# A change to a kernel

A Trainium2 kernel in raw Bass. Each change is traced through the code before it is run; then its result is given, and at the end why.

## The inputs

The reference program's inputs, by name, type and shape:

~~~text
x: float32 [32, 32, 512]
ctx_1024: float32 [32, 257, 512]
L0_xattn_Wq: float32 [512, 512]
L0_xattn_bq: float32 [512]
L0_xattn_Wk: float32 [512, 512]
L0_xattn_bk: float32 [512]
L0_xattn_Wv: float32 [512, 512]
L0_xattn_bv: float32 [512]
L0_xattn_Wo: float32 [512, 512]
L0_xattn_bo: float32 [512]
L0_xattn_raw_thresholds: float32 [16, 1, 1]
L0_attn_Wq: float32 [2, 8, 512, 64]
L0_attn_Wk: float32 [2, 8, 512, 64]
L0_attn_Wv: float32 [2, 8, 512, 64]
L0_attn_Wg: float32 [2, 512, 512]
L0_attn_Wo: float32 [2, 512, 512]
L0_attn_gn_scale: float32 [2, 512]
L0_attn_gn_bias: float32 [2, 512]
L0_attn_ln1_scale: float32 [2, 512]
L0_attn_ln1_bias: float32 [2, 512]
L0_attn_ln2_scale: float32 [2, 512]
L0_attn_ln2_bias: float32 [2, 512]
L0_attn_ffn_w1: float32 [2, 512, 2048]
L0_attn_ffn_w2: float32 [2, 2048, 512]
L0_ffn_router_w: float32 [8, 512]
L0_ffn_w_gate: float32 [8, 1024, 512]
L0_ffn_w_up: float32 [8, 1024, 512]
L0_ffn_w_down: float32 [8, 512, 1024]
~~~

## The kernel

This version passes the check below. Parts that the changes do not touch are left out, as marked.

~~~python
from contextlib import ExitStack
import numpy as np
import concourse.bass as bass
from concourse import mybir
F32 = mybir.dt.float32
F32R = mybir.dt.float32r
I32 = mybir.dt.int32
U32 = mybir.dt.uint32
ALU = mybir.AluOpType
ACT = mybir.ActivationFunctionType
AX = mybir.AxisListType
P = 128
D = 512
DC = D // P
# ... lines 15 to 39 left out
def wait_alone(eng, semaphore, value):
    value = eng.compute_val(value)
    eng.wait_ge(semaphore, 1)
    eng.wait_ge(semaphore, value)
def products(nc, out, terms, lhs, rhs):
    steps = [(t, a, b) for t in terms for a, b in PARTS]
    for n, (t, a, b) in enumerate(steps):
        last = nc.tensor.matmul(out, lhs(t, a), rhs(t, b), start=n == 0, stop=n == len(steps) - 1)
    return last
def build(nc, a, out, dbg=None):
    with ExitStack() as whole:
# ... lines 51 to 63 left out
        bank = [whole.enter_context(nc.psum_tensor(f"bank{i}", [P, 512], F32)) for i in range(8)]
# ... lines 65 to 70 left out
        A = keep("A", [P, NT, D])
        if dbg != "x1":
            xg = nc.dram_tensor("xg", (SLOTS, D), F32).ap()
            yg = nc.dram_tensor("yg", (SLOTS, D), F32).ap()
            retention_layers(nc, a, whole, holder, sem, bank, X, A, ident, vec, mhalf, xg)
            end_phase()
            if dbg is None or dbg == "x3":
                mixture(nc, a, out, whole, holder, sem, bank, X, A, ident, mhalf, xg, yg)
                return
            done = sem("dbg_done")
            with nc.Block() as block:
                @block.sync
                def _(sp):
                    sp.dma_start(out.rearrange("(t p) d -> p t d", p=P), A[:, :, :]).then_inc(done, 16)
# ... lines 85 to 94 left out
def cross_attention(nc, a, whole, holder, sem, bank, X, ident, vec, mhalf):
    def col(name, c=0):
        return vec[:, VEC[name] + c:VEC[name] + c + 1]
    with ExitStack() as phase:
# ... lines 99 to 107 left out
        with ExitStack() as inner:
# ... lines 109 to 126 left out
            w_hi, w_lo, cl_hi, cl_lo = sem("w_hi"), sem("w_lo"), sem("cl_hi"), sem("cl_lo")
# ... lines 128 to 131 left out
            with nc.Block() as block:
                @block.sync
                def _(sp):
# ... lines 135 to 147 left out
                    sp.wait_ge(w_lo, 1)
# ... lines 149 to 157 left out
                def _(dve):
# ... lines 159 to 165 left out
                    nc.vector.tensor_scalar(veps[:, :], mv[:, :, 1], 1e-5, None, ALU.add).then_inc(veps_ok, 1)
                    dve.wait_ge(w_hi, 1)
                    nc.vector.tensor_tensor(wq[:, 1, :, :], raw[0][:, :, :], r(wq[:, 0, :, :]), ALU.subtract).then_inc(w_lo, 1)
                    dve.wait_ge(rstd_ok, 1)
                    def turned_lo(t):
                        dve.wait_ge(xT_hi, t + 1)
                        nc.vector.tensor_tensor(xT[:, 1, :, t * P:(t + 1) * P], bank[t % 2][:, :].rearrange("p (c n) -> p c n", c=DC),
                                                r(xT[:, 0, :, t * P:(t + 1) * P]), ALU.subtract).then_inc(xT_lo, 1)
                    for t in range(NT):
# ... lines 175 to 178 left out
                        if t >= 1:
                            turned_lo(t - 1)
                    turned_lo(NT - 1)
                    for i in (1, 2):
                        dve.wait_ge(w_hi, i + 1)
                        nc.vector.tensor_tensor(weights[i][1][:, 1, :, :], raw[i][:, :, :], r(weights[i][1][:, 0, :, :]), ALU.subtract).then_inc(w_lo, 1)
# ... lines 185 to 187 left out
                        for n in range(4 * i - 4, 4 * i):
# ... lines 189 to 191 left out
                            nc.vector.scalar_tensor_tensor(qT[:, 1, dc, half * 512:(half + 1) * 512], bank[2 + n % 2][:, :], col("bq", dc),
                                                           r(hi), ALU.add, ALU.subtract).then_inc(q_lo, 1)
                    dve.wait_ge(w_hi, 4)
                    nc.vector.tensor_tensor(wo[:, 1, :, :], raw[0][:, :, :], r(wo[:, 0, :, :]), ALU.subtract).then_inc(w_lo, 1)
# ... lines 196 to 203 left out
                    nc.vector.tensor_tensor(th[:, 4, :], th[:, 1, :], th[:, 3, :], ALU.add).then_inc(th_dve, 1)
# ... lines 205 to 235 left out
                def _(pe):
# ... lines 237 to 245 left out
                    pe.wait_ge(w_lo, 1)
                    pe.wait_ge(xT_lo, NT)
                    for n in range(8):
# ... lines 249 to 251 left out
                        products(nc, bank[2 + n % 2][:, :], range(DC), lambda c, h: wq[:, h, c, dc * P:(dc + 1) * P],
                                 lambda c, h: xT[:, h, c, half * 512:(half + 1) * 512]).then_inc(q_ps, 1)
                    pe.wait_ge(w_lo, 2)
                    pe.wait_ge(cl_lo, 1)
                    products(nc, bank[4][:, :], range(DC), lambda c, h: cl[:, h, c, :], lambda c, h: wv[:, h, c, :]).then_inc(vl_ps, 1)
        with ExitStack() as inner:
# ... lines 258 to 288 left out
            with nc.Block() as block:
# ... lines 290 to 305 left out
                def _(pool):
# ... lines 307 to 326 left out
                    def body(it, first, last):
                        for k in range(BPT):
                            b = BPT * it + k
                            if not (first and k == 0):
# ... lines 331 to 333 left out
                            if not (last and k == BPT - 1):
                                if not (first and k == 0):
                                    pool.wait_ge(v_ps, 2 * b)
                                context_lo(it, k + 1, b + 1)
                            if k == 2 and not first:
                                add_bias(it - 1)
                    def add_bias(t):
                        pool.wait_ge(x1_sum, t + 1)
                        xt = X[:, bass.ds(t, 1), :].rearrange("p o d -> p (o d)")
                        nc.gpsimd.tensor_tensor(xt, xt, bo_bc[:, :], ALU.add).then_inc(x1_ok, 1)
# ... lines 344 to 351 left out
                def _(act):
# ... lines 353 to 368 left out
                    def body(it, first, last):
                        for k in range(BPT):
                            b = BPT * it + k
                            begin = first and k == 0
                            if not begin:
# ... lines 374 to 376 left out
                            for dc in range(DC):
                                act.wait_ge(k_ps, DC * b + dc + 1)
                                nc.scalar.activation(kT[:, 0, dc, :], bank[dc % 2][:, 0:SKE], ACT.Identity, bias=col("bk", dc)).then_inc(k_hi, 1)
                                if dc == 0 and not begin:
                                    exps(b - 1, (2, 3))
                            if not begin:
# ... lines 383 to 388 left out
                            if k == 0 and not first:
# ... lines 390 to 399 left out
                def _(dve):
# ... lines 401 to 408 left out
                    def turned_lo(b):
                        for kt in range(2):
                            dve.wait_ge(pT_hi, 3 * b + kt + 1)
                            nc.vector.tensor_tensor(pT[:, 1, kt, :, :], bank[4 + kt][:, :].rearrange("p (c n) -> p c n", c=DC),
                                                    r(pT[:, 0, kt, :, :]), ALU.subtract).then_inc(pT_lo, 1)
                        dve.wait_ge(pT_hi, 3 * b + 3)
                        nc.vector.tensor_tensor(pTl[:, 1, :, :], bank[6][0:32, :].rearrange("p (c n) -> p c n", c=DC),
                                                r(pTl[:, 0, :, :]), ALU.subtract).then_inc(pT_lo, 1)
# ... lines 417 to 421 left out
                    def heads(k, b):
                        dve.wait_ge(pv_ps, b + 1)
                        for g in range(HPC):
                            rows = slice(g * XD, (g + 1) * XD)
                            nc.vector.tensor_tensor(oT[rows, :, k * S:(k + 1) * S],
                                                    bank[7][rows, :].rearrange("p (c n) -> p c n", c=DC)[:, :, g * S:(g + 1) * S],
                                                    vec[rows, VEC["bv"]:VEC["bv"] + DC].unsqueeze(2).broadcast_to([XD, DC, S]),
                                                    ALU.add).then_inc(oT_ok, 1)
# ... lines 430 to 443 left out
                    def add_x(t):
                        dve.wait_ge(o_ps, t + 1)
                        xt = X[:, bass.ds(t, 1), :].rearrange("p o d -> p (o d)")
                        nc.vector.tensor_tensor(xt, bank[7][:, :], xt, ALU.add).then_inc(x1_sum, 1)
                    def body(it, first):
                        for k in range(BPT):
                            b = BPT * it + k
                            begin = first and k == 0
                            for dc in range(DC):
                                dve.wait_ge(k_hi, DC * b + dc + 1)
                                nc.vector.scalar_tensor_tensor(kT[:, 1, dc, :], bank[dc % 2][:, 0:SKE], col("bk", dc), r(kT[:, 0, dc, :]),
                                                               ALU.add, ALU.subtract).then_inc(k_lo, 1)
                                if not begin and dc == 0:
                                    weigh(b - 1, (0, 1))
                                if not begin and dc == 1:
                                    weigh(b - 1, (2, 3))
                                    reciprocal(b - 1)
                            if k == 1 and not first:
                                add_x(it - 1)
                            if not begin:
                                turned_lo(b - 1)
                            for kt in range(2):
                                dve.wait_ge(v_hi, 2 * b + kt + 1)
                                nc.vector.tensor_tensor(v[k % 2][:, 1, kt, :], bank[kt][:, :], r(v[k % 2][:, 0, kt, :]), ALU.subtract).then_inc(v_lo, 1)
                                if kt == 0 and not begin:
# ... lines 469 to 471 left out
                            if k == 0 and not first:
# ... lines 473 to 478 left out
                    turned_lo(NB - 1)
# ... lines 480 to 483 left out
                def _(pe):
                    def turn(b):
                        pe.wait_ge(pn_ok, b + 1)
                        for kt in range(2):
                            for c in range(DC):
                                last = nc.tensor.transpose(bank[4 + kt][:, c * P:(c + 1) * P], pr[:, c, kt * P:(kt + 1) * P], ident[:, :])
                            last.then_inc(p_turned, 1)
                        pe.wait_ge(plast_ok, b + 1)
                        for c in range(DC):
                            last = nc.tensor.transpose(bank[6][0:32, c * P:(c + 1) * P], plast[:, c, :], ident[:, :])
                        last.then_inc(p_turned, 1)
                    def attend(k, b, t_sum):
# ... lines 496 to 498 left out
                        for c in range(DC):
# ... lines 500 to 502 left out
                            last = products(nc, bank[7][:, cols], range(3), lambda s, h: steps[s][0](h), lambda s, h: steps[s][1](h))
                        last.then_inc(pv_ps, 1)
                    def score(b, cs, begin):
                        for c in cs:
                            pe.wait_ge(k_lo, DC * b + c + 1)
                            if not (begin and c < 2):
# ... lines 509 to 511 left out
                            products(nc, bank[2 + c % 2][:, 0:SKE], range(1), lambda _, h: qbd[:, h, c, :],
                                     lambda _, h: kT[:, h, c, :]).then_inc(s_ps, 1)
                    def project(t):
                        pe.wait_ge(oT_lo, t + 1)
                        products(nc, bank[7][:, :], range(DC), lambda c, h: oT_hl[:, h, c, :], lambda c, h: wo[:, h, c, :]).then_inc(o_ps, 1)
                    def body(it, first):
                        for k in range(BPT):
                            b = BPT * it + k
                            begin = first and k == 0
                            pe.wait_ge(ctx_lo, b + 1)
                            for dc in range(DC):
                                if dc < 2 and not begin:
# ... lines 524 to 526 left out
                                products(nc, bank[dc % 2][:, 0:SKE], range(DC), lambda c, h: wk[:, h, c, dc * P:(dc + 1) * P],
                                         lambda c, h: ctx[k % 2][:, h, c, :]).then_inc(k_ps, 1)
                            if k == 1 and not first:
                                project(it - 1)
                            if not begin:
                                turn(b - 1)
                            for kt in range(2):
                                pe.wait_ge(k_lo, DC * b + 3 + kt)
                                products(nc, bank[kt][:, :], range(DC), lambda c, h: ctx[k % 2][:, h, c, kt * P:(kt + 1) * P],
                                         lambda c, h: wv[:, h, c, :]).then_inc(v_ps, 1)
                                if kt == 0 and not begin:
                                    if not (first and k == 1):
                                        pe.wait_ge(oT_ok, HPC * (b - 1))
                                    attend(k - 1, b - 1, it if k == 1 and not first else None)
                                score(b, (2 * kt, 2 * kt + 1), begin)
# ... lines 542 to 544 left out
                    turn(NB - 1)
# ... lines 546 to 548 left out
def retention_layers(nc, a, whole, holder, sem, bank, X, A, ident, vec, mhalf, xg):
    with ExitStack() as phase:
# ... lines 551 to 581 left out
        yT = sba("yT", [P, 2, DC, P], F32R)
# ... lines 583 to 591 left out
        names = """zero_ok zeroed tab_in gn_in w_hi w_lo a0_ok st_ok ag_ok ve_ok rs_ok xh_ok x_turned xf_ok xn_hi xn_lo
            q_ps k_ps v_ps g_ps rc_ok qk_ok qk_turned qkT_hi qkT_lo v_hi v_lo sw_ok sws_ok s_ps pf_ok p_hi p_lo o_ps
            gst_ok gmv_ok gve_ok grs_ok cen_ok hn_ok ya_ok y_ok y_turned yT_hi yT_lo wo_ps res_ok
# ... lines 595 to 599 left out
        def tile_of(tensor, t):
            if isinstance(t, int):
                return tensor[:, t, :]
            return tensor[:, bass.ds(t, 1), :].rearrange("p o d -> p (o d)")
        def pairs(eng, body):
            body(0, True, False)
            with eng.Fori(1, NT // 2 - 1) as it:
                body(it, False, False)
            body(NT // 2 - 1, False, True)
        halves = [slice(0, 32), slice(32, 64)]
        def split_halves(ap):
            return ap.rearrange("p (h two e) -> p h two e", two=2, e=E // 2)
        with nc.Block() as block:
            @block.sync
            def _(sp):
                sp.dma_start(rot[:, :, :], a["rot"]).then_inc(m["tab_in"], 16)
                sp.dma_start(decay[:, :, :, :], a["decay"]).then_inc(m["tab_in"], 16)
                with sp.Fori(0, L) as layer:
                    sp.wait_ge(m["ffn_ok"], 8 * layer + 1)
                    sp.dma_start(gn_bc[:, :, :], a["gn"][bass.ds(layer, 1), :, :, :].rearrange("o p k d -> p (o k) d")).then_inc(m["gn_in"], 16)
                    sp.dma_start(lnv[:, :, :, :], a["lnv"][bass.ds(layer, 1), :, :].rearrange("o p n -> p (o n)")).then_inc(m["gn_in"], 16)
                    for j in range(10):
                        if j >= 2:
# ... lines 623 to 629 stand in the diff
                            for k in range(FS):
                                n = 32 * layer + 16 * half + FS * it + k
                                sp.wait_ge(m["f_hi"], n + 1)
                                sp.wait_ge(m["f_lo"], n + 1)
                                sp.dma_start(fraw[k][:, :], a["wf"][bass.ds(layer, 1), bass.ds(FS * it + k, 1), :, :].rearrange("o q p n -> p (o q n)")).then_inc(f_in[k], 16)
            @block.gpsimd
            def _(pool):
                nc.gpsimd.memset(zero[:, :], 0.0).then_inc(m["zero_ok"], 1)
                pool.wait_ge(m["zero_ok"], 1)
                pool.dma_start(xg.rearrange("(n p) d -> p n d", p=P), zero[:, :].unsqueeze(1).broadcast_to([P, SLOTS // P, D])).then_inc(m["zeroed"], 16)
                def root(src, dst, n, ok, value, done):
                    pool.wait_ge(ok, value)
                    nc.gpsimd.tensor_tensor(dst, src, mhalf[:, 0:n], ALU.pow).then_inc(done, 1)
                root(veps[:, :], rstd[:, :], NT, m["ln0_ve"], 1, m["ln0_rs"])
                with pool.Fori(0, L) as layer:
                    n0 = 8 * layer
                    def combine(n, j):
                        pool.wait_ge(m["rc_ok"], 4 * n + 2 * j + 2)
                        c4, s4, o4 = (split_halves(z[:, j, :]) for z in (rc, rs, qk))
                        nc.gpsimd.tensor_tensor(o4[:, :, 0, :], c4[:, :, 0, :], s4[:, :, 1, :], ALU.subtract).then_inc(m["qk_ok"], 1)
                        nc.gpsimd.tensor_tensor(o4[:, :, 1, :], c4[:, :, 1, :], s4[:, :, 0, :], ALU.add).then_inc(m["qk_ok"], 1)
                    def norm_root(n):
                        root(veps[:, 0:1], rstd[:, 0:1], 1, m["ve_ok"], n + 1, m["rs_ok"])
                    norm_root(n0)
                    pool.wait_ge(m["gn_in"], 32 * layer + 32)
                    def body(it, first, last):
                        for k in range(2):
                            n = n0 + 2 * it + k
                            begin, end = first and k == 0, last and k == 1
                            combine(n, 0)
                            combine(n, 1)
                            if not begin:
                                root(gve[:, :], grs[:, :], H, m["gve_ok"], n, m["grs_ok"])
                                pool.wait_ge(m["ya_ok"], n)
                                pool.wait_ge(m["y_ok"], n)
# ... lines 665 to 673 left out
                    root(gve[:, :], grs[:, :], H, m["gve_ok"], n0 + 8, m["grs_ok"])
                    root(veps[:, :], rstd[:, :], NT, m["ve2_ok"], layer + 1, m["rs2_ok"])
                pool.wait_ge(m["zeroed"], 16)
            @block.scalar
            def _(act):
                for _ in range(FS):
                    act.sem_inc(m["f_hi"], 1)
                    act.sem_inc(m["down_ps"], 1)
                with act.Fori(0, L) as layer:
                    n0 = 8 * layer
                    def weights_hi(j):
                        act.wait_ge(w_in[j % 2], 80 * layer + 16 * (j // 2) + 16)
# ... lines 686 to 690 left out
                                                 bias=lnv[:, name, 1, c:c + 1]).then_inc(done, 1)
                    def norm_hi(n, k):
                        scale_columns(n, 0, bank[7], m["x_turned"], n + 1, m["xf_ok"])
                        act.wait_ge(m["xf_ok"], DC * (n + 1))
                        nc.scalar.activation(xn[k][:, 0, :, :], xf[:, :, :], ACT.Copy).then_inc(m["xn_hi"], 1)
                    weights_hi(0)
                    act.wait_ge(m["gn_in"], 32 * layer + 32)
                    norm_hi(n0, 0)
                    def turned_hi(dst, bk):
                        return nc.scalar.activation(dst, bk[:, :].rearrange("p (c n) -> p c n", c=DC), ACT.Copy)
                    def body(it, first, last):
                        for k in range(2):
                            n = n0 + 2 * it + k
                            begin, end = first and k == 0, last and k == 1
                            if begin:
                                for j in range(1, 10):
                                    weights_hi(j)
                            act.wait_ge(m["v_ps"], n + 1)
                            nc.scalar.activation(vv[:, 0, :], bank[2][:, :], ACT.Copy).then_inc(m["v_hi"], 1)
                            act.wait_ge(m["g_ps"], n + 1)
# ... lines 711 to 724 stand in the diff
                    pairs(act, body)
                    act.wait_ge(m["y_turned"], n0 + 8)
                    turned_hi(yT[:, 0, :, :], bank[6]).then_inc(m["yT_hi"], 1)
                    def weights2_hi(k, n):
                        act.wait_ge(m["down_ps"], n + 1)
                        act.wait_ge(f_in[k], 16 // FS * (n - k) + 16)
                        nc.scalar.activation(fw[k][:, 0, :], fraw[k][:, :], ACT.Copy).then_inc(m["f_hi"], 1)
                    act.wait_ge(m["wo_ps"], n0 + 8)
                    for t in range(NT):
                        n = n0 + t
                        if t >= 1:
                            act.wait_ge(m["x2_lo"], n)
                        scale_columns(n, 1, bank[t], m["x2_turned"], n + 1, m["xf2_ok"])
                        act.wait_ge(m["xf2_ok"], DC * (n + 1))
                        nc.scalar.activation(x2T[:, 0, :, t * P:(t + 1) * P], xf[:, :, :], ACT.Copy).then_inc(m["x2_hi"], 1)
                        if t in (1, 2):
                            weights2_hi(t - 1, 32 * layer + t - 1)
                    def hidden_hi(k, n):
                        act.wait_ge(m["up_ps"], n + 1)
                        nc.scalar.activation(hh[k % 2][:, 0, :], bank[k % 2][:, :], ACT.Gelu_apprx_tanh).then_inc(m["h_hi"], 1)
                        nc.scalar.activation(hf32[k % 2][:, :], bank[k % 2][:, :], ACT.Gelu_apprx_tanh).then_inc(m["h_ok"], 1)
                    with act.Fori(0, 2 * FC // FS - 1) as it:
                        for k in range(FS):
                            n = 2 * FC * layer + FS * it + k
                            hidden_hi(k, n)
                            weights2_hi((k + 2) % FS, n + 2)
                    for k in range(FS):
                        n = 2 * FC * layer + 2 * FC - FS + k
                        hidden_hi(k, n)
                        if k < 2:
                            weights2_hi(k + 2, n + 2)
            @block.vector
            def _(dve):
                for t in range(NT):
                    nc.vector.bn_stats(stats[:, t, :], X[:, t, :]).then_inc(m["ln0_st"], 1)
                for t in range(NT):
                    dve.wait_ge(m["ln0_st"], t + 1)
                    nc.vector.bn_aggr(mv[:, t, :], stats[:, t, :]).then_inc(m["ln0_ag"], 1)
                dve.wait_ge(m["ln0_ag"], NT)
                nc.vector.tensor_scalar(veps[:, :], mv[:, :, 1], 1e-5, None, ALU.add).then_inc(m["ln0_ve"], 1)
                dve.wait_ge(m["ln0_rs"], 1)
                for t in range(NT):
# ... lines 767 to 772 stand in the diff
                with dve.Fori(0, L) as layer:
                    n0 = 8 * layer
                    def weights_lo(j):
                        dve.wait_ge(m["w_hi"], 10 * layer + j + 1)
                        cols = slice(j * 256, (j + 1) * 256)
                        nc.vector.tensor_tensor(wa[:, 1, :, cols], wraw[j % 2][:, :, :], r(wa[:, 0, :, cols]), ALU.subtract).then_inc(m["w_lo"], 1)
                    def norm_stats(n, t):
                        nc.vector.bn_stats(stats[:, 0, :], tile_of(A, t)).then_inc(m["st_ok"], 1)
                        wait_alone(dve, m["st_ok"], n + 1)
                        nc.vector.bn_aggr(mv[:, 0, :], stats[:, 0, :]).then_inc(m["ag_ok"], 1)
                        dve.wait_ge(m["ag_ok"], n + 1)
                        nc.vector.tensor_scalar(veps[:, 0:1], mv[:, 0, 1:2], 1e-6, None, ALU.add).then_inc(m["ve_ok"], 1)
                    def norm_apply(n, t):
                        dve.wait_ge(m["rs_ok"], n + 1)
                        nc.vector.tensor_scalar(xh[0][:, :], tile_of(A, t), mv[:, 0, 0:1], rstd[:, 0:1], ALU.subtract, ALU.mult).then_inc(m["xh_ok"], 1)
                    def norm_lo(n, k):
                        dve.wait_ge(m["xn_hi"], n + 1)
                        nc.vector.tensor_tensor(xn[k][:, 1, :, :], xf[:, :, :], r(xn[k][:, 0, :, :]), ALU.subtract).then_inc(m["xn_lo"], 1)
                    norm_stats(n0, 0)
                    norm_apply(n0, 0)
                    weights_lo(0)
                    norm_lo(n0, 0)
                    def rotate(n, j):
                        dve.wait_ge(m["q_ps" if j == 0 else "k_ps"], n + 1)
                        src = bank[j][:, :].rearrange("p (g e) -> p g e", e=E // 2)
                        for z, w in ((rc, 2 * j), (rs, 2 * j + 1)):
                            nc.vector.tensor_tensor(z[:, j, :].rearrange("p (g e) -> p g e", e=E // 2), src,
                                                    rot[:, w:w + 1, :].broadcast_to([P, 2 * H, E // 2]), ALU.mult).then_inc(m["rc_ok"], 1)
                    def group_norm(n):
                        dve.wait_ge(m["o_ps"], n)
                        for h in range(H):
                            nc.vector.bn_stats(gst[:, h, :], bank[7][:, h * E:(h + 1) * E]).then_inc(m["gst_ok"], 1)
                        wait_alone(dve, m["gst_ok"], H * n)
                        for h in range(H):
                            nc.vector.bn_aggr(gmv[:, h, :], gst[:, h, :]).then_inc(m["gmv_ok"], 1)
                        dve.wait_ge(m["gmv_ok"], H * n)
                        nc.vector.tensor_scalar(gve[:, :], gmv[:, :, 1], 1e-6, None, ALU.add).then_inc(m["gve_ok"], 1)
                        heads = lambda z: z.rearrange("p (h e) -> p h e", e=E)
                        nc.vector.tensor_tensor(heads(y[:, :]), heads(bank[7][:, :]), gmv[:, :, 0:1].broadcast_to([P, H, E]), ALU.subtract).then_inc(m["cen_ok"], 1)
                        dve.wait_ge(m["grs_ok"], n)
                        dve.wait_ge(m["cen_ok"], n)
                        nc.vector.tensor_tensor(heads(y[:, :]), heads(y[:, :]), grs[:, :].unsqueeze(2).broadcast_to([P, H, E]), ALU.mult).then_inc(m["hn_ok"], 1)
                        dve.wait_ge(m["sws_ok"], 2 * n)
                        dve.wait_ge(m["hn_ok"], n)
                        nc.vector.tensor_tensor(y[:, :], y[:, :], sws[:, 0, :], ALU.mult).then_inc(m["ya_ok"], 1)
                        dve.wait_ge(m["ya_ok"], n)
                        nc.vector.tensor_tensor(y[:, :], y[:, :], sws[:, 1, :], ALU.add).then_inc(m["y_ok"], 1)
                    def turned_lo(dst, bk, hi):
# ... lines 821 to 827 stand in the diff
                            n = n0 + t
                            begin, end = first and k == 0, last and k == 1
                            if begin:
                                for j in range(1, 4):
                                    weights_lo(j)
                            rotate(n, 0)
                            rotate(n, 1)
                            if begin:
                                for j in range(4, 10):
                                    weights_lo(j)
                            if not begin:
                                group_norm(n)
                            dve.wait_ge(m["v_hi"], n + 1)
# ... lines 841 to 849 stand in the diff
                                dve.wait_ge(m["qkT_hi"], 2 * n + j + 1)
# ... lines 851 to 858 stand in the diff
                            for j in range(2):
                                nc.vector.tensor_tensor(pf[:, j, :, :], bank[2 + j][:, :].rearrange("p (c n) -> p c n", c=DC),
# ... lines 861 to 870 stand in the diff
                    for t in range(NT):
                        nc.vector.bn_aggr(mv[:, t, :], stats[:, t, :]).then_inc(m["ag2_ok"], 1)
                    dve.wait_ge(m["ag2_ok"], n0 + 8)
                    nc.vector.tensor_scalar(veps[:, :], mv[:, :, 1], 1e-6, None, ALU.add).then_inc(m["ve2_ok"], 1)
                    dve.wait_ge(m["rs2_ok"], layer + 1)
                    def weights2_lo(k, n):
                        dve.wait_ge(m["f_hi"], n + FS + 1)
                        nc.vector.tensor_tensor(fw[k][:, 1, :], fraw[k][:, :], r(fw[k][:, 0, :]), ALU.subtract).then_inc(m["f_lo"], 1)
                    def norm2_lo(t):
                        dve.wait_ge(m["x2_hi"], n0 + t + 1)
                        cols = slice(t * P, (t + 1) * P)
                        nc.vector.tensor_tensor(x2T[:, 1, :, cols], xf[:, :, :], r(x2T[:, 0, :, cols]), ALU.subtract).then_inc(m["x2_lo"], 1)
                    for t in range(NT):
                        if t >= 2:
                            dve.wait_ge(m["x2_turned"], n0 + t - 1)
                        if t in (3, 4):
                            weights2_lo(t - 3, 2 * FC * layer + t - 3)
                        nc.vector.tensor_scalar(xh[t % 2][:, :], A[:, t, :], mv[:, t, 0:1], rstd[:, t:t + 1], ALU.subtract, ALU.mult).then_inc(m["xh2_ok"], 1)
                        if t >= 1:
                            norm2_lo(t - 1)
# ... lines 891 to 897 left out
                    for half in range(2):
                        b = 2 * FC * layer + FC * half
# ... lines 900 to 904 left out
                        for j in range(4):
                            nc.vector.tensor_tensor(A[:, 4 * half + j, :], bank[4 + j][:, :], A[:, 4 * half + j, :], ALU.add).then_inc(m["ffn_ok"], 1)
                    dve.wait_ge(m["ffn_ok"], n0 + 9)
            @block.tensor
            def _(pe):
                with pe.Fori(0, L) as layer:
                    n0 = 8 * layer
                    def turn(src, bk):
                        for c in range(DC):
                            last = nc.tensor.transpose(bk[:, c * P:(c + 1) * P], src[:, c * P:(c + 1) * P], ident[:, :])
                        return last
                    def project(which, bk, k):
                        return products(nc, bk[:, :], range(DC), lambda c, h: xn[k][:, h, c, :],
                                        lambda c, h: wa[:, h, c, which * D:(which + 1) * D])
                    def apply_scores(n):
                        pe.wait_ge(m["p_lo"], 2 * n)
                        pe.wait_ge(m["v_lo"], n)
                        for h in range(H):
                            last = products(nc, bank[7][:, h * E:(h + 1) * E], range(1), lambda _, i: p_hl[:, i, h % 2, h // 2, :],
                                            lambda _, i: vv[:, i, h * E:(h + 1) * E])
# ... lines 925 to 931 stand in the diff
                    def body(it, first, last):
                        for k in range(2):
                            n = n0 + 2 * it + k
                            begin, end = first and k == 0, last and k == 1
# ... lines 936 to 943 stand in the diff
                            else:
                                pe.wait_ge(m["rc_ok"], 4 * n)
                            project(1, bank[1], k).then_inc(m["k_ps"], 1)
                            if not begin:
                                apply_scores(n)
                                pe.wait_ge(m["pf_ok"], 2 * n)
                            else:
                                pe.wait_ge(m["w_lo"], 10 * layer + 6)
                            project(2, bank[2], k).then_inc(m["v_ps"], 1)
# ... lines 953 to 973 stand in the diff
                            for h in range(H):
                                rows = slice((h % 2) * E, (h % 2 + 1) * E)
                                c = h // 2
                                last_mm = products(nc, bank[2 + h % 2][:, c * P:(c + 1) * P], range(1), lambda _, i: qkT[rows, 1, i, c, :],
                                                   lambda _, i: qkT[rows, 0, i, c, :])
# ... lines 979 to 987 stand in the diff
                        turn(xh[t % 2], bank[t]).then_inc(m["x2_turned"], 1)
                    def up(n, k, half):
                        pe.wait_ge(m["f_lo"], n + FS + 1)
                        products(nc, bank[k % 2][:, :], range(DC), lambda c, h: fw[k][:, h, c * P:(c + 1) * P],
                                 lambda c, h: x2T[:, h, c, half * 512:(half + 1) * 512]).then_inc(m["up_ps"], 1)
                    def down(n, k, start, stop):
                        pe.wait_ge(m["h_lo"], n + 1)
                        for j in range(4):
                            for i, (x, w) in enumerate(PARTS):
                                last = nc.tensor.matmul(bank[4 + j][:, :], hh[k % 2][:, x, j * P:(j + 1) * P], fw[k][:, w, D:2 * D],
                                                        start=start and i == 0, stop=stop and i == 2)
                        last.then_inc(m["down_ps"], 1)
                    def chunks(n, half, begin=False, end=False):
                        for k in range(FS):
                            if not (end and k == FS - 1):
                                up(n + k + 1, (k + 1) % FS, half)
                            elif half == 0:
                                up(n + k + 1, 0, 1)
                            if begin and k == 0:
                                pe.wait_ge(m["x2_lo"], n0 + NT) if half == 0 else pe.wait_ge(m["ffn_ok"], n0 + 4 + 1)
                            down(n + k, k, begin and k == 0, end and k == FS - 1)
                    wait_alone(pe, m["x2_lo"], n0 + 4)
                    for half in range(2):
                        b = 2 * FC * layer + FC * half
                        if half == 0:
                            up(b, 0, 0)
                        chunks(b, half, begin=True)
# ... lines 1015 to 1017 left out
def mixture(nc, a, out, whole, holder, sem, bank, X, A, ident, mhalf, xg, yg):
    with ExitStack() as phase:
# ... lines 1020 to 1023 left out
        with ExitStack() as inner:
# ... lines 1025 to 1060 left out
            with nc.Block() as block:
# ... lines 1062 to 1066 left out
                def _(pool):
# ... lines 1068 to 1070 left out
                    for t in range(NT):
                        for k in range(2):
                            nc.gpsimd.indirect_dma_start(out=xg[:, :], out_offset=bass.IndirectOffsetOnAxis(ap=slot[:, k, t:t + 1], axis=0),
                                                         in_=A[:, t, :], in_offset=None).then_inc(m["scattered"], 16)
# ... lines 1075 to 1087 left out
                def _(dve):
                    for t in range(NT):
                        nc.vector.tensor_tensor(X[:, t, :], X[:, t, :], A[:, t, :], ALU.add).then_inc(m["x2_ok"], 1)
# ... lines 1091 to 1097 left out
                    nc.vector.tensor_scalar(veps[:, :], mv[:, :, 1], 1e-5, None, ALU.add).then_inc(m["ve_ok"], 1)
# ... lines 1099 to 1105 left out
                    for t in range(NT):
                        nc.vector.tensor_scalar(A[:, t, :], X[:, t, :], mv[:, t, 0:1], rstd[:, t:t + 1], ALU.subtract, ALU.mult).then_inc(m["xh_ok"], 1)
# ... lines 1108 to 1129 left out
                    nc.vector.tensor_tensor(both[:, :, :], hot[:, 0, :, :], hot[:, 1, :, :], ALU.add).then_inc(m["both_ok"], 1)
                    dve.wait_ge(m["odds_ok"], 1)
                    link(nc.vector.tensor_scalar(sum1[:, :], odds[:, :], 1.0, None, ALU.add))
# ... lines 1133 to 1137 left out
                    for t in range(NT):
                        link(nc.vector.tensor_tensor(cum[:, t + 1, :], cum[:, t, :], cnt[:, 1, t, :], ALU.add))
                    link(nc.vector.tensor_scalar(groups[:, 0, :], cum[:, NT, :], 0.0, None, ALU.is_gt))
                    for j in range(1, TOK // GT):
                        link(nc.vector.scalar_tensor_tensor(groups[:, j, :], cum[:, NT, :], float(j * GT), groups[:, j - 1, :], ALU.is_gt, ALU.add))
                    per_expert = groups[:, TOK // GT - 1, :]
                    link(nc.vector.tensor_tensor(tri[:, :, :], before, per_expert.unsqueeze(1).broadcast_to([P, NE, NE]), ALU.mult))
                    link(nc.vector.tensor_reduce(gs[:, 0, :], tri[:, :, :], AX.X, ALU.add))
                    link(nc.vector.tensor_tensor(gs[:, 1, :], gs[:, 0, :], per_expert, ALU.add))
                    link(nc.vector.tensor_scalar(gs[:, 2, :], gs[:, 0, :], float(GT), None, ALU.mult))
                    link(nc.vector.tensor_tensor(where[:, 0, :, :], cnt[:, 0, :, :], cum[:, 0:NT, :], ALU.add))
                    link(nc.vector.tensor_tensor(where[:, 1, :, :], where[:, 0, :, :], gs[:, 2, :].unsqueeze(1).broadcast_to([P, NT, NE]), ALU.add))
                    for k in range(2):
                        link(nc.vector.tensor_tensor(picked[:, k, :, :], hot[:, k, :, :], where[:, 1, :, :], ALU.mult))
                    link(nc.vector.tensor_reduce(slotf[:, :, :], picked[:, :, :, :], AX.X, ALU.add))
# ... lines 1153 to 1155 left out
                    link(nc.vector.tensor_reduce(gsum[:, :], ge[:, :, :], AX.X, ALU.add))
# ... lines 1157 to 1159 left out
                def _(pe):
                    def score(t):
                        pe.wait_ge(m["lo"], t + 1)
                        products(nc, bank[2][:, t * NE:(t + 1) * NE], range(DC), lambda c, h: xr[t % 2][:, h, c, :],
                                 lambda c, h: rw_hl[:, h, c, :]).then_inc(m["logit_ps"], 1)
                    pe.wait_ge(m["rw_lo"], 1)
                    for t in range(NT):
# ... lines 1167 to 1169 left out
                        for c in range(DC):
                            last = nc.tensor.transpose(bank[t % 2][:, c * P:(c + 1) * P], A[:, t, c * P:(c + 1) * P], ident[:, :])
# ... lines 1172 to 1180 left out
        with ExitStack() as inner:
# ... lines 1182 to 1190 left out
            names = """x_in x_turned x_hi x_lo w_hi w_lo step_ps si_ok hid_ok h_turned h_hi h_lo y_ok y_out""".split()
# ... lines 1192 to 1207 left out
            with nc.Block() as block:
                @block.sync
                def _(sp):
                    x_v = xg.rearrange("(g t p) d -> g p t d", p=P, t=2)
                    def load(g, pos, expert):
                        n = slot_before(g, pos)
                        if n is not None:
                            sp.wait_ge(m["w_hi"], n)
                            sp.wait_ge(m["w_lo"], n)
# ... lines 1217 to 1220 left out
                    def body(g, first):
                        expert = sp.value_load(group_expert[0:1, bass.ds(g, 1)], min_val=0, max_val=NE - 1)
                        load(g, G0, expert)
                        if not first:
# ... lines 1225 to 1238 left out
                def _(act):
# ... lines 1240 to 1264 left out
                    def store(g, n, first):
                        act.wait_ge(m["step_ps"], n)
                        if not first:
                            act.wait_ge(m["y_out"], 16 * g)
                        for t in range(2):
                            nc.scalar.activation(yb[:, t, :], bank[4 + t][:, :], ACT.Copy).then_inc(m["y_ok"], 1)
                        act.wait_ge(m["y_ok"], 2 * g + 2)
                        act.dma_start(y_v[bass.ds(g, 1), :, :, :].rearrange("o p t d -> p (o t) d"), yb[:, :, :]).then_inc(m["y_out"], 16)
                    def body(g, first, second=False):
                        if not first:
# ... lines 1275 to 1278 left out
                        if not first:
# ... lines 1280 to 1303 left out
                def _(dve):
                    def split_lo(g, pos):
                        dve.wait_ge(m["w_hi"], count(g, pos))
                        nc.vector.tensor_tensor(w[pos % 3][:, 1, :, :], raw[pos % 3][:, :, :], r(w[pos % 3][:, 0, :, :]), ALU.subtract).then_inc(m["w_lo"], 1)
# ... lines 1308 to 1322 left out
                    def body(g, first):
                        if not first:
# ... lines 1325 to 1348 left out
                def _(pe):
                    def wide(g, pos, banks):
                        pe.wait_ge(m["w_lo"], count(g, pos))
                        for t in range(2):
                            last = products(nc, bank[banks + t][:, :], range(DC), lambda c, h: xT[:, h, t, c, :], lambda c, h: w[pos % 3][:, h, c, :])
                        last.then_inc(m["step_ps"], 1)
                    def down(n, pos, j):
                        pe.wait_ge(m["w_lo"], n)
# ... lines 1357 to 1375 left out
                    def body(g, first, last=False):
                        pe.wait_ge(m["x_lo"], 2 * g + 2)
                        wide(g, G0, 0)
                        if not first:
# ... lines 1380 to 1389 left out
                        if not first:
                            pe.wait_ge(m["y_ok"], 2 * g)
# ... lines 1392 to 1403 left out
        with ExitStack() as inner:
# ... lines 1405 to 1408 left out
            with nc.Block() as block:
# ... lines 1410 to 1416 left out
                def _(dve):
                    for t in range(NT):
                        dve.wait_ge(got[t], 32)
                        nc.vector.scalar_tensor_tensor(X[:, t, :], rows[:, t, 0, :], gate[:, 0, t:t + 1], X[:, t, :], ALU.mult, ALU.add).then_inc(part, 1)
                        dve.wait_ge(part, t + 1)
                        nc.vector.scalar_tensor_tensor(X[:, t, :], rows[:, t, 1, :], gate[:, 1, t:t + 1], X[:, t, :], ALU.mult, ALU.add).then_inc(summed, 1)
# ... lines 1423 to 1461 left out
    vecs.append(np.repeat(thr.reshape(DC, HPC), XD, axis=1).T)
# ... lines 1463 to 1504 left out
~~~

## The check

Each version is built for the chip and then run in the instruction-level simulator with its race detector on. The run must end, and the outputs must be finite and agree with the reference within bounds. A version can fail by a data race, a semaphore race, a deadlock, NaN or inf, wrong values, a read of memory that it has not written, or a refusal by the build. The simulator fills memory that was never written with NaN and refuses most reads of bytes that still belong to an earlier tile.

## Change 1, to the kernel above

~~~diff
--- before.py
+++ after.py
@@ -623,7 +623,7 @@
                             sp.wait_ge(m["w_hi"], 10 * layer + j - 1)
                             sp.wait_ge(m["w_lo"], 10 * layer + j - 1)
                         sp.dma_start(wraw[j % 2][:, :, :], a["wa"][bass.ds(layer, 1), j, :, :].rearrange("o p (c n) -> p (o c) n", c=DC)).then_inc(w_in[j % 2], 16)
-                    wait_alone(sp, m["res_ok"], 8 * layer + 8)
+                    wait_alone(sp, m["res_ok"], 8 * layer + 9)
                     sp.wait_ge(m["wo_ps"], 8 * layer + 8)
                     with sp.Fori(0, 2) as half:
                         with sp.Fori(0, FC // FS) as it:
@@ -711,14 +711,14 @@
                             if not begin:
                                 act.wait_ge(m["sws_ok"], 2 * n)
                             nc.scalar.activation(sw[:, :], bank[3][:, :], ACT.Silu).then_inc(m["sw_ok"], 1)
-                            if not begin:
-                                act.wait_ge(m["y_turned"], n)
-                                turned_hi(yT[:, 0, :, :], bank[6]).then_inc(m["yT_hi"], 1)
                             for j in range(2):
                                 act.wait_ge(m["qk_turned"], 2 * n + j + 1)
                                 turned_hi(qkT[:, j, 0, :, :], bank[4 + j]).then_inc(m["qkT_hi"], 1)
                             if not end:
                                 norm_hi(n + 1, 1 - k)
+                            if not begin:
+                                act.wait_ge(m["y_turned"], n)
+                                turned_hi(yT[:, 0, :, :], bank[6]).then_inc(m["yT_hi"], 1)
                             for j in range(2):
                                 act.wait_ge(m["pf_ok"], 2 * n + j + 1)
                                 nc.scalar.activation(p_hl[:, 0, j, :, :], pf[:, j, :, :], ACT.Copy).then_inc(m["p_hi"], 1)
@@ -767,6 +767,7 @@
                     nc.vector.tensor_scalar(A[:, t, :], X[:, t, :], mv[:, t, 0:1], rstd[:, t:t + 1], ALU.subtract, ALU.mult).then_inc(m["a0_ok"], 1)
                 dve.wait_ge(m["a0_ok"], NT)
                 dve.sem_inc(m["ffn_ok"], 1)
+                dve.sem_inc(m["res_ok"], 1)
                 for _ in range(FS):
                     dve.sem_inc(m["f_lo"], 1)
                 dve.wait_ge(m["tab_in"], 32)
@@ -821,7 +822,7 @@
                         return nc.vector.tensor_tensor(dst, bk[:, :].rearrange("p (c n) -> p c n", c=DC), r(hi), ALU.subtract)
                     def residual(n, t):
                         dve.wait_ge(m["wo_ps"], n + 1)
-                        nc.vector.tensor_tensor(tile_of(A, t), bank[6][:, :], tile_of(A, t), ALU.add).then_inc(m["res_ok"], 1)
+                        nc.vector.tensor_tensor(tile_of(A, t), bank[0][:, :], tile_of(A, t), ALU.add).then_inc(m["res_ok"], 1)
                     def body(it, first, last):
                         for k in range(2):
                             t = 2 * it + k
@@ -841,9 +842,6 @@
                             nc.vector.tensor_tensor(vv[:, 1, :], bank[2][:, :], r(vv[:, 0, :]), ALU.subtract).then_inc(m["v_lo"], 1)
                             if not end:
                                 norm_stats(n + 1, t + 1)
-                            if not begin:
-                                dve.wait_ge(m["yT_hi"], n)
-                                turned_lo(yT[:, 1, :, :], bank[6], yT[:, 0, :, :]).then_inc(m["yT_lo"], 1)
                             if not end:
                                 norm_apply(n + 1, t + 1)
                             for j in range(2):
@@ -851,8 +849,11 @@
                                 turned_lo(qkT[:, j, 1, :, :], bank[4 + j], qkT[:, j, 0, :, :]).then_inc(m["qkT_lo"], 1)
                             if not end:
                                 norm_lo(n + 1, 1 - k)
+                            if not first:
+                                residual(n - 2, t - 2)
                             if not begin:
-                                residual(n - 1, t - 1)
+                                dve.wait_ge(m["yT_hi"], n)
+                                turned_lo(yT[:, 1, :, :], bank[6], yT[:, 0, :, :]).then_inc(m["yT_lo"], 1)
                             dve.wait_ge(m["s_ps"], n + 1)
                             if not begin:
                                 dve.wait_ge(m["p_lo"], 2 * n)
@@ -861,10 +862,11 @@
                                                         decay[:, j, :, :], ALU.mult).then_inc(m["pf_ok"], 1)
                     pairs(dve, body)
                     group_norm(n0 + 8)
+                    residual(n0 + 6, 6)
                     dve.wait_ge(m["yT_hi"], n0 + 8)
                     turned_lo(yT[:, 1, :, :], bank[6], yT[:, 0, :, :]).then_inc(m["yT_lo"], 1)
                     residual(n0 + 7, 7)
-                    dve.wait_ge(m["res_ok"], n0 + 8)
+                    dve.wait_ge(m["res_ok"], n0 + 9)
                     for t in range(NT):
                         nc.vector.bn_stats(stats[:, t, :], A[:, t, :]).then_inc(m["st2_ok"], 1)
                     wait_alone(dve, m["st2_ok"], n0 + 8)
@@ -925,7 +927,7 @@
                         last.then_inc(m["o_ps"], 1)
                     def project_out(n):
                         pe.wait_ge(m["yT_lo"], n)
-                        products(nc, bank[6][:, :], range(DC), lambda c, h: yT[:, h, c, :],
+                        products(nc, bank[0][:, :], range(DC), lambda c, h: yT[:, h, c, :],
                                  lambda c, h: wa[:, h, c, 4 * D:5 * D]).then_inc(m["wo_ps"], 1)
                     pe.wait_ge(m["xh_ok"], n0 + 1)
                     turn(xh[0], bank[7]).then_inc(m["x_turned"], 1)
@@ -936,8 +938,10 @@
                             pe.wait_ge(m["xn_lo"], n + 1)
                             if begin:
                                 pe.wait_ge(m["w_lo"], 10 * layer + 2)
+                            elif first:
+                                pe.wait_ge(m["rc_ok"], 4 * n - 2)
                             else:
-                                pe.wait_ge(m["rc_ok"], 4 * n - 2)
+                                pe.wait_ge(m["res_ok"], n - 1)
                             project(0, bank[0], k).then_inc(m["q_ps"], 1)
                             if begin:
                                 pe.wait_ge(m["w_lo"], 10 * layer + 4)
@@ -953,21 +957,20 @@
                             if begin:
                                 pe.wait_ge(m["w_lo"], 10 * layer + 8)
                             project(3, bank[3], k).then_inc(m["g_ps"], 1)
-                            if not begin:
-                                pe.wait_ge(m["y_ok"], n)
-                                if not (first and k == 1):
-                                    pe.wait_ge(m["res_ok"], n - 1)
-                                turn(y, bank[6]).then_inc(m["y_turned"], 1)
                             for j in range(2):
                                 pe.wait_ge(m["qk_ok"], 4 * n + 2 * j + 2)
                                 turn(qk[:, j, :], bank[4 + j]).then_inc(m["qk_turned"], 1)
                             if not end:
                                 pe.wait_ge(m["xh_ok"], n + 2)
                                 turn(xh[0], bank[7]).then_inc(m["x_turned"], 1)
+                            if not first:
+                                pe.wait_ge(m["rc_ok"], 4 * n + 2)
+                                project_out(n - 1)
                             if not begin:
-                                if first:
-                                    pe.wait_ge(m["w_lo"], 10 * layer + 10)
-                                project_out(n)
+                                pe.wait_ge(m["y_ok"], n)
+                                turn(y, bank[6]).then_inc(m["y_turned"], 1)
+                            if first and k == 1:
+                                pe.wait_ge(m["w_lo"], 10 * layer + 10)
                             pe.wait_ge(m["qkT_lo"], 2 * n + 2)
                             pe.wait_ge(m["v_lo"], n + 1)
                             pe.wait_ge(m["sw_ok"], n + 1)
@@ -979,9 +982,10 @@
                             last_mm.then_inc(m["s_ps"], 1)
                     pairs(pe, body)
                     apply_scores(n0 + 8)
+                    project_out(n0 + 7)
                     pe.wait_ge(m["y_ok"], n0 + 8)
-                    pe.wait_ge(m["res_ok"], n0 + 7)
                     turn(y, bank[6]).then_inc(m["y_turned"], 1)
+                    pe.wait_ge(m["res_ok"], n0 + 8)
                     project_out(n0 + 8)
                     for t in range(NT):
                         pe.wait_ge(m["xh2_ok"], n0 + t + 1)
~~~

### Trace

1. The hunks, in the diff's order.
 - sp: the `res_ok` wait goes from 8*layer+8 to 8*layer+9.
 - act: the bank 6 → `yT[:,0]` copy moves after the `qkT` copies and `norm_hi`.
 - dve start-up: one `sem_inc` on `res_ok`.
 - `residual` reads bank 0, not bank 6.
 - dve body: `turned_lo` of yT moves later, after `residual(n - 2, t - 2)`, which replaces `residual(n - 1, t - 1)`.
 - dve tail: `residual(n0 + 6, 6)` is added and the final wait becomes n0+9.
 - `project_out` writes bank 0.
 - pe: `project(0)` waits on `res_ok >= n - 1` outside the first pair.
 - pe body: `turn(y, bank[6])` moves later and `project_out(n - 1)` replaces `project_out(n)`.
 - pe tail: `project_out(n0 + 7)` is added and the `res_ok` wait moves to n0+8.

2. Counting `res_ok`. With the initial 1, `residual(m)` brings it to m+2. Layer 0 performs residual 0..5 in body tiles 2..7 (`if not first`, n-2), then 6 and 7 in the tail: eight additions, total 9. SP and DVE both wait for 9. Layer 1 runs 8..15 and reaches 17 = 8*1+9. The dynamic index t-2 starts at 0 for it=1. The start-up increment precedes every residual on DVE, and `ffn_ok` is seeded in the same place. The counts agree.

3. Counting `wo_ps`. `project_out(v)` handles tile v-1. Body tiles 2..7 of layer 0 issue v = 1..6, and the tail issues 7 and 8, so `wo_ps` ends at 8. `residual(n - 2, t - 2)` waits for `wo_ps >= n-1`, the value produced by `project_out(n - 1)` in the same tile. At n=2 that is 1, at n=7 it is 6. In the tail `residual(6)` waits for 7 and `residual(7)` for 8. SP and ACT still wait for 8.

4. Can the new order form a cycle? Tile n, middle trip.
 - PE: qk turns, xh turn, `project_out(n - 1)`, y turn, scores.
 - ACT: qkT copies, `norm_hi(n + 1)`, then `y_turned >= n`. This follows the PE order.
 - DVE: `norm_apply`, qkT low halves, `norm_lo`, residual, yT low half, `s_ps`.
 PE's `project_out(n - 1)` needs `yT_lo >= n-1`, made in DVE's tile n-1 before that tile's `s_ps` wait, and `rc_ok >= 4n+2`, made early in DVE's tile n. Scores need `qkT_lo`, `v_lo` and `sw_ok`, none of which waits for scores of n. In the tail DVE runs `group_norm(n0 + 8)`, fed by `apply_scores(n0 + 8)`, then `residual(n0 + 6)`, fed by `project_out(n0 + 7)`. No cycle is found.

5. Bank 0 inside the body. Does `project_out(n - 1)` destroy q while `rotate(n, 0)` reads it? `rotate(n, 0)` makes the increments 4n+1 and 4n+2, and `pe.wait_ge(m["rc_ok"], 4 * n + 2)` stands directly before. Does `project(0)` of tile n destroy the preceding wo result? That result, from tile n-1, belongs to `residual(n - 3)`, which brings `res_ok` to n-1, exactly the wait. At n=n0+3 the count n0+2 is `residual(n0)`. Correct.

6. The old `rc_ok >= 4n-2` wait is gone for non-first tiles. For n>=n0+3 the previous tile's `rc_ok` wait gives 4(n-1)+2. At n=n0+2 the previous tile is in the first pair and has no `project_out`. But there PE waited for `qk_ok` up to 4(n0+1)+4, which Pool raises after waiting for `rc_ok` to the same count. That closes it through Pool.

7. Bank 7. `turn(xh[0], bank[7])` lost the `y_ok` wait that stood before it. Do group norm's reads of bank 7 finish first? It now follows only `xh_ok >= n+2`. `norm_apply(n + 1, t + 1)` comes after `group_norm(n)`, inside which DVE waits for `gst_ok` and `cen_ok`, the two readers of bank 7. So `xh_ok` carries them.

8. Bank 6. `turn(y, bank[6])` lost its `res_ok` wait. The remaining readers are the two yT copies. `project_out(n - 1)`, just before, waits for `yT_lo >= n-1`; DVE made that after `yT_hi >= n-1`, so both reads of the previous tile are finished. At n0+1 there is no earlier turn in the layer. In the tail `project_out(n0 + 7)` supplies the wait for n0+7.

9. yT and y. ACT overwrites `yT[:,0]` after `y_turned >= n`. `project_out(n - 1)` reads the old yT just before that turn on PE, and the Trainium skill's TensorE page says matmuls start and complete in program order. DVE overwrites `yT[:,1]` after `residual(n - 2, t - 2)` waited for `wo_ps >= n-1`. y is rewritten by `group_norm(n + 1)` after DVE's wait for `yT_hi >= n`, hence after the turn. The `w_lo` wait for 10*layer+10 is at tile n0+1, before the first `project_out` at n0+2.

10. The tail and bank 0. The result of `project_out(n0 + 6)` belongs to `residual(n0 + 5)`, `res_ok` n0+7. The tail's `project_out(n0 + 7)` overwrites bank 0 with no printed `res_ok` wait before it. Is the read finished? Before it PE waits for `yT_lo >= n0+7`, raised by the `turned_lo` that DVE issues directly after `residual(n0 + 5)`, and for `p_lo >= 2n0+16`, whose source `pf` comes later still on DVE. The Trainium skill's PSUM page calls VectorE's queue strict FIFO, and the VectorE page says the next op does not start until the pipe empties. That page warns that this does not make written data visible to a following read, and that unheld instructions may start earlier. Here the earlier access to bank 0 is a read, and the signal comes from a later instruction's completion, with the `yT_hi` wait between and, for `p_lo`, a chain through PE's `s_ps`, DVE, and the `pf` readers. A read that long past is ordered in practice. It rests on DVE order rather than its own semaphore, so some doubt remains about a strict detector.

11. The rest of the tail. `project_out(n0 + 8)` overwrites bank 0 after `res_ok >= n0+8`, which is `residual(n0 + 6)`. The next writer of bank 0 is `turn(xh[0], bank[0])` after `xh2_ok`, which DVE raises after `res_ok >= n0+9`. A is read by `bn_stats` only after that same wait. Operands stay legal: `residual` has one PSUM input and one from SBUF, and bank 0 is [P, 512] fp32, the shape of bank 6.

12. Forecast. Counts, order and values agree, and each moved write has a guard. The riskiest access is the tail write of bank 0 against `residual(n0 + 5)`; the line that closes it is `pe.wait_ge(m["yT_lo"], n)`, with `p_lo` behind it, by VectorE's in-order queue. If anything fails, it would be a race report there. A pass is the likelier result.

Verdict before the run: it passes the check (chance of passing: 75 in 100).

### Result

The version passed the check.

## Why change 1 passed

A near version deadlocked:

~~~text
DeadlockException: Deadlock detected!
simulate(): machine quiescent with 44 timeline(s) still parked — deadlock:
  core 0 I-3213: parked on SemWait { wait: SyncWait { sync_type: semaphore, id: 146, ant_name: Some("r_res_ok"), wait_mode: sem_ge_imm, wait_value: Some(1), wait_reg: None }, receive_overhead_ns: 0 }
  core 0 I-3391: parked on SemWait { wait: SyncWait { sync_type: semaphore, id: 120, ant_name: Some("r_rc_ok"), wait_mode: sem_ge_reg, wait_value: None, wait_reg: Some("Pool_tmp_3388") }, receive_overhead_ns: 35 }
[cut]
~~~

From that version to this one:

~~~diff
--- before.py
+++ after.py
@@ -624,5 +624,5 @@
                             sp.wait_ge(m["w_lo"], 10 * layer + j - 1)
                         sp.dma_start(wraw[j % 2][:, :, :], a["wa"][bass.ds(layer, 1), j, :, :].rearrange("o p (c n) -> p (o c) n", c=DC)).then_inc(w_in[j % 2], 16)
-                    wait_alone(sp, m["res_ok"], 8 * layer + 8)
+                    wait_alone(sp, m["res_ok"], 8 * layer + 9)
                     sp.wait_ge(m["wo_ps"], 8 * layer + 8)
                     with sp.Fori(0, 2) as half:
@@ -768,4 +768,5 @@
                 dve.wait_ge(m["a0_ok"], NT)
                 dve.sem_inc(m["ffn_ok"], 1)
+                dve.sem_inc(m["res_ok"], 1)
                 for _ in range(FS):
                     dve.sem_inc(m["f_lo"], 1)
@@ -822,5 +823,5 @@
                     def residual(n, t):
                         dve.wait_ge(m["wo_ps"], n + 1)
-                        nc.vector.tensor_tensor(tile_of(A, t), bank[6][:, :], tile_of(A, t), ALU.add).then_inc(m["res_ok"], 1)
+                        nc.vector.tensor_tensor(tile_of(A, t), bank[0][:, :], tile_of(A, t), ALU.add).then_inc(m["res_ok"], 1)
                     def body(it, first, last):
                         for k in range(2):
@@ -866,5 +867,5 @@
                     turned_lo(yT[:, 1, :, :], bank[6], yT[:, 0, :, :]).then_inc(m["yT_lo"], 1)
                     residual(n0 + 7, 7)
-                    dve.wait_ge(m["res_ok"], n0 + 8)
+                    dve.wait_ge(m["res_ok"], n0 + 9)
                     for t in range(NT):
                         nc.vector.bn_stats(stats[:, t, :], A[:, t, :]).then_inc(m["st2_ok"], 1)
@@ -985,5 +986,5 @@
                     pe.wait_ge(m["y_ok"], n0 + 8)
                     turn(y, bank[6]).then_inc(m["y_turned"], 1)
-                    pe.wait_ge(m["res_ok"], n0 + 7)
+                    pe.wait_ge(m["res_ok"], n0 + 8)
                     project_out(n0 + 8)
                     for t in range(NT):
~~~

The easiest place to break is PE's new wait `pe.wait_ge(m["res_ok"], n - 1)` before `project(0, bank[0], k)` in the first tile that is not `first`, n = n0+2. It asks for n0+1. In layer 0 that is 1, and no residual can supply it: `residual(0, 0)` is issued in DVE's tile 2 and waits for `wo_ps` 1, which comes from `project_out(1)`, later on PE in the same tile. `dve.sem_inc(m["res_ok"], 1)` supplies it. In layer 1 (n0 = 8) the wait is for 9, which layer 0 leaves behind.

The near version lacked that increment. `res_ok` stayed at 0, PE never issued `project(0)` of tile 2, `rotate` got no `q_ps`, and Pool parked on `r_rc_ok` in `combine`. The parked `res_ok` wait with immediate value 1 is likely SP's, the first wait in `wait_alone(sp, m["res_ok"], ...)`. PE's own parked wait is not among the lines shown. SP's target, DVE's last one and PE's in the tail are one higher so that the same residuals are still awaited; the `n - 1` in PE's body stays, so with the seed it asks for one residual fewer.

The deciding rule comes from the code: a wait must not need an increment that follows it on its own chain.

The trace in hindsight. The forecast was right. Step 2 decided most of it: it recounted the seed, with `residual(m)` bringing `res_ok` to m+2 and layer 0 ending at 9. The gap is the first trip of the new wait. Step 5 started at n0+3, and step 4 looked for a cycle without testing `res_ok >= n - 1` at n0+2, the only trip per layer in which the seed or the previous layer's total must meet it. Step 10's open doubt, the tail write of bank 0 against `residual(n0 + 5)`, is settled for the simulator's detector; a chip was not run. Step 10 rested partly on DVE queue order, though `yT_lo` n0+7 is a later DVE completion.

To carry over. When a software-pipelined loop delays a consumer by a tile and its producer waits on the consumer's semaphore, test the first trip that waits: the count must not need an increment that follows the wait on its own chain. Here it comes from a seed or an earlier layer, and every later target must include that seed.
